# A change to a kernel

A Trainium2 kernel in raw Bass. Each change is traced through the code before it is run; then its result is given, and at the end why.

## The kernel

This version passes the check below. Parts that the changes do not touch are left out, as marked.

~~~python
from contextlib import ExitStack
import concourse.bass as bass
from concourse import mybir
ALU = mybir.AluOpType
ACT = mybir.ActivationFunctionType
AX = mybir.AxisListType
F32 = mybir.dt.float32
F32R = mybir.dt.float32r
# ... lines 9 to 14 stand in the diff
    NE, _, FH = W1.shape
    KD = D // P
    KF = FH // P
    L = T // P
    MS = 4
    NM = L // MS
    assert NS == P and D == 512 and FH == 256 and L == 8 and T == P * L
    x_v = x.rearrange("b (c j) d -> b c j d", j=L)
    out_v = out.rearrange("b (c j) d -> b c j d", j=L)
    x1_dram = nc.dram_tensor("x1_scratch", [NB, T, D], F32).ap()
    x1_v = x1_dram.rearrange("b (c j) d -> b c j d", j=L)
    with ExitStack() as ctx:
        def sb(name, shape, dt=F32):
            return ctx.enter_context(nc.sbuf_tensor(name, shape, dt))
        def sem(name):
            return ctx.enter_context(nc.semaphore(name))
        def pair(name, cols):
            return sb(name + "_hi", [P, cols], F32R), sb(name + "_lo", [P, cols], F32R)
        s1_w = pair("s1w", KD * FH)
        s2_w = pair("s2w", KF * NS)
        b_w = pair("bw", KD * NS)
        c_w = pair("cw", D)
# ... lines 37 to 45 stand in the diff
        xin = sb("xin", [P, L, D])
        xres = sb("xres", [P, L, D])
        work = sb("work", [P, L, D])
        xT_hi = sb("xT_hi", [P, L, KD, P], F32R)
        xT_lo = sb("xT_lo", [P, L, KD, P], F32R)
        x2T_hi = sb("x2T_hi", [P, MS, KD, P], F32R)
        x2T_lo = sb("x2T_lo", [P, MS, KD, P], F32R)
        h1_hi = sb("h1_hi", [P, KF, MS * P], F32R)
        h1_lo = sb("h1_lo", [P, KF, MS * P], F32R)
        h2_hi = sb("h2_hi", [P, KF, MS * P], F32R)
        h2_lo = sb("h2_lo", [P, KF, MS * P], F32R)
# ... lines 57 to 60 left out
        hs_hi = sb("hs_hi", [P, 2, P], F32R)
        hs_lo = sb("hs_lo", [P, 2, P], F32R)
# ... lines 63 to 69 stand in the diff
        st6 = sb("st6", [P, 4, 6])
        mv1 = sb("mv1", [P, L, 2])
# ... lines 72 to 75 left out
        mvx = sb("mvx", [P, L, 2])
        rsx = sb("rsx", [P, L])
# ... lines 78 to 96 stand in the diff
                    ft_hi=L, sig_ok=NM * KF, s_ok=NM,
# ... lines 98 to 104 stand in the diff
        lo_pool = sem("weights_lo_pool")
        pw_mm = sem("pw_mm")
# ... lines 107 to 116 stand in the diff
            "pr", "h", "hr", "hr1", "y", "acc")}
        def body_at(name, b, i=0):
            k = BODY[name]
            return b * k + (k if k == 16 else i + 1)
# ... lines 121 to 128 left out
        raw = {"s1": work_f[:, 0:KD * FH], "b": work_f[:, KD * FH:KD * (FH + NS)],
               "s2": u[:, MS:MS + KF, :].rearrange("p a b -> p (a b)"),
# ... lines 131 to 151 stand in the diff
        at = {k: apt[:, i, :] for i, k in enumerate(POW)}
        idx = {k: i for i, k in enumerate(POW)}
# ... lines 154 to 165 left out
        LAST_BANKS = dict(zip(range(MS, L), (TM[2], TM[0], *TR)))
        def z_bank(rep, j):
            return LAST_BANKS[j] if rep == NB else tm_bank(f"z{j}")
        def ft_bank(rep, j):
# ... lines 170 to 181 stand in the diff
        def slot(ring, name):
            size, order = ring
# ... lines 184 to 197 left out
        def fm_bank(name):
            return FM[slot(FM_RING, name)]
        def tr_bank(name):
            return TR[slot(TR_RING, name)]
        def hf_row(name):
            return hf[:, slot(HF_RING, name), :]
        def wait_free(eng, ring, name, b, rep, freed):
            prev, back = before(ring, name, rep)
            if prev is None:
                return
            batch_of = b + (back + shift(prev))
            item = int(prev[1]) if len(prev) == 2 else KF * int(prev[1]) + int(prev[2])
            sem_name = freed[prev[0]]
# ... lines 211 to 219 stand in the diff
        q_h = [work[:, 5, i * FH:(i + 1) * FH].rearrange("p (f n) -> p f n", n=P) for i in range(2)]
        q_small = work[:, 6, :]
        q_mv, q_rs, q_d = q_small[:, 0:2], q_small[:, 2:3], q_small[:, 3:4]
        q_lg, q_mx, q_pr = q_small[:, 8:16], q_small[:, 16:24], q_small[:, 24:24 + NE]
        q_wr = xres[:, 0, 0:KD * NE].rearrange("p (k n) -> p k n", n=NE)
# ... lines 225 to 227 left out
        q_w2 = [rows(xin, 2).rearrange("p (k n) -> p k n", n=D), rows(xin, 6).rearrange("p (k n) -> p k n", n=D)]
        q_s1 = rows(xres, 2).rearrange("p (k n) -> p k n", n=FH)
        q_s2 = rows(xres, 4).rearrange("p (k n) -> p k n", n=D)
        x1_t = x1_dram.rearrange("b t d -> (b t) d")
        out_t = out.rearrange("b t d -> (b t) d")
        def take(eng, name, n=1):
            eng.wait_ge(EDGE[name], n)
            eng.sem_inc(EDGE[name], -n)
        def if_routed(eng):
            eng.wait_ge(flag_ok, 1)
# ... lines 238 to 240 left out
        def _(eng):
            def load(name, src, n):
                eng.dma_start(raw[name] if name in ("c", "r") else kt(raw[name], n), src).then_inc(w_ld[name], 16)
# ... lines 244 to 249 left out
            eng.dma_start(PA, A).then_inc(w_ld["a"], 16)
            eng.dma_start(at[1], AT).then_inc(w_ld["a"], 16)
            eng.dma_start(ident[:, :], eye).then_inc(w_ld["a"], 16)
            load("s1", tiles(s1T), FH)
            eng.wait_ge(lo_pool, LO_POOL["constants"])
            for row, src, dst in BIAS_ROWS:
                eng.dma_start(dst[row:row + 1, :], src[None, :]).then_inc(w_ld["bias"], 16)
            load_x(0, 1)
            load("b", tiles(BwT), NS)
            load("s2", tiles(s2T), NS)
            with nc.allow_non_contiguous_dma(reason="bias columns"):
                eng.dma_start(b_col[:, 0:2], s1b.rearrange("(k p) -> p k", p=P)).then_inc(w_ld["small"], 16)
                eng.dma_start(b_col[:, 2:3], s2b.rearrange("(k p) -> p k", p=P)).then_inc(w_ld["small"], 16)
                eng.dma_start(b_col[:, 3:4], Bb.rearrange("(k p) -> p k", p=P)).then_inc(w_ld["small"], 16)
            load("g", tiles(gwT), D)
            load("d", tiles(DwT), D)
            load("c", CwT, D)
# ... lines 267 to 274 stand in the diff
                    for m in range(NM):
                        load_x(b + 1, m)
                if rep == 0:
                    eng.wait_ge(lo_pool, LO_POOL["d"])
                for m in range(NM):
                    js = slice(m * MS, (m + 1) * MS)
                    if rep > 0:
                        if m == NM - 1:
# ... lines 283 to 285 left out
                        if m < NM - 1:
# ... lines 287 to 311 left out
            with if_routed(eng):
# ... lines 313 to 316 left out
                with eng.Fori(0, NT) as t:
                    eng.dma_start(q_x1, x1_t[bass.ts(t, P), :]).then_inc(EDGE["x_in"], 16)
# ... lines 319 to 326 left out
                    eng.dma_start(out_t[bass.ts(t, P), :], q_o).then_inc(EDGE["o_st"], 16)
                    take(eng, "o_st", 16)
        @block.tensor
        def _(eng):
# ... lines 331 to 334 left out
            def power(i):
                if i == 0:
                    eng.wait_ge(w_ld["a"], 3 * 16)
# ... lines 338 to 340 left out
                eng.matmul(SC[:, 0:P], lhsT, rhs, start=True, stop=True).then_inc(pw_mm, 1)
            def scan_step(b, rep, i):
                if i == 0:
                    eng.wait_ge(S["u_ok"], prep_at("u_ok", b, NM - 1))
                else:
                    eng.wait_ge(S["scan_ok"], body_at("scan_ok", b, i - 1))
# ... lines 347 to 360 left out
                m.then_inc(S["scan_done"], 1)
            def G(b, rep, j, steps={}):
# ... lines 363 to 365 left out
                for k in range(KD):
                    m = mm3(ps, (xT_hi[:, j, k, :], xT_lo[:, j, k, :]),
                            [w[:, k * D:(k + 1) * D] for w in g_w], False, k == KD - 1)
                    if k == KD - 1:
                        m.then_inc(S["g_done"], 1)
                    if k in steps:
                        scan_step(b, rep, steps[k])
            def Y(b, rep, j):
# ... lines 374 to 379 left out
                eng.wait_ge(S["hs_hi_ok"], body_at("hs_hi_ok", b, j))
                eng.wait_ge(S["hs_lo_ok"], body_at("hs_lo_ok", b, j))
                mm3(ps, (hs_hi[:, j % 2, :], hs_lo[:, j % 2, :]), [w[:, :] for w in c_w], False, True)\
                    .then_inc(S["y_done"], 1)
# ... lines 384 to 387 left out
            def T(b, rep, j):
                wait_free(eng, TR_RING, f"t{j}", b, rep, TR_FREED)
                eng.wait_ge(S["xn2_ok"], body_at("xn2_ok", b, j))
                transposes(tr_bank(f"t{j}"), work[:, j, :]).then_inc(S["t_done"], 1)
# ... lines 392 to 398 left out
            def W1f(b, rep, m, f):
                name = f"w{m}{f}"
                i = b + shift(name)
                if f == 0:
                    eng.wait_ge(S["t_hi"], body_at("t_hi", i, m * MS + MS - 1))
                    eng.wait_ge(S["t_lo"], body_at("t_lo", i, m * MS + MS - 1))
                wait_free(eng, FM_RING, name, b, rep, FM_FREED)
                for k in range(KD):
                    o = k * FH + f * P
# ... lines 408 to 428 stand in the diff
                if s == 0:
                    eng.wait_ge(S["h2hi_ok"], body_at("h2hi_ok", i, KF * m + KF - 1))
                    eng.wait_ge(S["h2lo_ok"], body_at("h2lo_ok", i, KF * m + KF - 1))
                if rep < NB or j < MS + 2:
                    wait_free(eng, TM_RING, f"z{j}", b, rep, TM_FREED)
                else:
                    eng.wait_ge(S["t_lo"], body_at("t_lo", i, L - 1))
# ... lines 436 to 442 stand in the diff
                if f == 0:
                    eng.wait_ge(S["ft_hi"], prep_at("ft_hi", b + 1, m * MS + MS - 1))
                    eng.wait_ge(S["ft_lo"], prep_at("ft_lo", b + 1, m * MS + MS - 1))
                wait_free(eng, FM_RING, name, b, rep, FM_FREED)
                js = slice(m * MS, (m + 1) * MS)
                for k in range(KD):
                    o = k * FH + f * P
                    r = mm3(fm_bank(name)[:, :], [w[:, o:o + P] for w in s1_w],
                            (xT_hi[:, js, k, :], xT_lo[:, js, k, :]), k == 0, k == KD - 1)
                r.then_inc(S["h_done"], 1)
            def B(b, rep, m):
                js = slice(m * MS, (m + 1) * MS)
                wait_free(eng, FM_RING, f"b{m}", b, rep, FM_FREED)
# ... lines 456 to 459 left out
            def SG(b, rep, m):
                wait_free(eng, FM_RING, f"s{m}", b, rep, FM_FREED)
                ps = fm_bank(f"s{m}")[:, :]
                for f in range(KF):
                    hi, lo = [w[:, f * NS:(f + 1) * NS] for w in s2_w]
                    eng.wait_ge(S["h1hi_ok"], prep_at("h1hi_ok", b + 1, KF * m + f))
                    eng.matmul(ps, hi, h1_hi[:, f, :], start=(f == 0), stop=False)
                    eng.matmul(ps, lo, h1_hi[:, f, :], start=False, stop=False)
                    eng.wait_ge(S["h1lo_ok"], prep_at("h1lo_ok", b + 1, KF * m + f))
                    r = eng.matmul(ps, hi, h1_lo[:, f, :], start=False, stop=(f == KF - 1))
                r.then_inc(S["s_done"], 1)
            def tail_and_scan(b, rep):
# ... lines 472 to 479 left out
                W1f(*a, 1, 0)
                scan_step(*a, 2)
# ... lines 482 to 488 stand in the diff
                W2(*a, 5)
# ... lines 490 to 496 stand in the diff
            def body(b, rep):
                a = (b, rep)
# ... lines 499 to 533 left out
                if prep:
                    FT(*a, 6)
# ... lines 536 to 544 stand in the diff
                    W2(*a, 2)
                    H(*a, 1, 0)
# ... lines 547 to 550 left out
                    B(*a, 1)
# ... lines 552 to 561 stand in the diff
                    W2(*a, 2)
                    T(*a, 7)
                    W2(*a, 3)
            def parts_of(name, lo, lo_at):
                eng.wait_ge(hi_ok, HI[name])
# ... lines 567 to 609 left out
            eng.wait_ge(hi_ok, HI["g"])
# ... lines 611 to 619 stand in the diff
                body(b, 1)
            tail_and_scan(NB - 1, NB - 1)
# ... lines 622 to 629 stand in the diff
                for f in range(KF):
                    for k in range(KD):
                        r = eng.matmul(TM[0][:, f * P:(f + 1) * P], w1[:, k, f * P:(f + 1) * P], q_xT[:, k, :],
                                       start=(k == 0), stop=(k == KD - 1))
                r.then_inc(EDGE["h"], 1)
                take(eng, "hr")
                for f in range(KF):
                    r = eng.matmul(TM[1][:, :], q_h[1][:, f, :], w2[:, f, :], start=(f == 0), stop=(f == KF - 1))
                r.then_inc(EDGE["y"], 1)
                take(eng, "acc")
            with if_routed(eng):
                take(eng, "ws_in", 48)
                with eng.Fori(0, NT) as t:
# ... lines 643 to 647 left out
                    r.then_inc(EDGE["lg"], 1)
# ... lines 649 to 656 left out
        def _(eng):
            def high_part(name):
                load = "bias" if name in ("by", "bg") else name
                eng.wait_ge(w_ld[load], 16 * (len(BIAS_ROWS) if load == "bias" else 1))
                eng.activation(PARTS[name][0], raw[name], ACT.Copy).then_inc(hi_ok, 1)
            def copy_power(i):
                eng.wait_ge(pw_mm, i + 1)
                eng.activation(POWERS[i][0], SC[:, 0:P], ACT.Copy).then_inc(pw_cp, 1)
            def gate(b, rep, j):
                eng.wait_ge(S["g_done"], body_at("g_done", b, j))
# ... lines 667 to 669 left out
                elif rep == 0 and j in (0, 2, 3, 4):
                    eng.wait_ge(*{0: (lo_pool, LO_POOL["s1"]), 2: (lo_dve, LO_DVE["b"]), 3: (lo_pool, LO_POOL["c"]),
                                  4: (lo_pool, LO_POOL["f2"])}[j])
                eng.activation(work[:, j, :], tm_bank(f"g{j}")[:, :], ACT.Sigmoid).then_inc(S["gate_ok"], 1)
            def hs(b, rep, j):
                if j < L - 1:
                    eng.wait_ge(S["scan_ok"], body_at("scan_ok", b, 5 + j))
                if j >= 2:
                    eng.wait_ge(S["y_done"], body_at("y_done", b, j - 2))
                src = u[:, j, :] if j < L - 1 else carry[:, 1:P + 1]
                eng.activation(hs_hi[:, j % 2, :], src, ACT.Copy).then_inc(S["hs_hi_ok"], 1)
# ... lines 681 to 689 stand in the diff
                eng.wait_ge(S["ft_done"], prep_at("ft_done", b + 1, j))
                if rep >= 0:
                    eng.wait_ge(S["y_done"], body_at("y_done", b, j))
                eng.activation(xT_hi[:, j, :, :], ft_bank(rep, j)[:, :].rearrange("p (k n) -> p k n", n=P), ACT.Copy)\
                   .then_inc(S["ft_hi"], 1)
            def hidden(b, rep, m, f):
                name = f"w{m}{f}"
                i = b + shift(name)
                eng.wait_ge(S["w1_done"], body_at("w1_done", i, KF * m + f))
                wait_free(eng, HF_RING, name, b, rep, HF_FREED)
# ... lines 700 to 710 stand in the diff
                wait_free(eng, HF_RING, name, b, rep, HF_FREED)
                eng.activation(hf_row(name), fm_bank(name)[:, :], ACT.Sigmoid, bias=b_col[:, f:f + 1])\
                   .then_inc(S["sig_ok"], 1)
            def s_gate(b, rep, m):
                eng.wait_ge(S["s_done"], prep_at("s_done", b + 1, m))
                if m or rep >= 0:
                    eng.wait_ge(S["u_ok"], prep_at("u_ok", b + 1 if m else b, (m - 1) % NM))
                eng.activation(sg[:, :], fm_bank(f"s{m}")[:, :], ACT.Sigmoid, bias=b_col[:, 2:3])\
                   .then_inc(S["s_ok"], 1)
            def zn(b, rep, j):
                eng.wait_ge(S["z_nm"], body_at("z_nm", b + shift(f"z{j}"), j))
                eng.activation(work[:, j, :], z_bank(rep, j)[:, :], ACT.Identity, bias=nmz[:, j:j + 1],
                               scale=rsz[:, j:j + 1]).then_inc(S["zn_ok"], 1)
            def tail_and_scan(b, rep):
                a = (b, rep)
                tail = rep > 0
                gate(*a, 0)
                if tail:
                    hidden(*a, 1, 0)
# ... lines 730 to 736 stand in the diff
                    zn(*a, 5)
                hs(*a, 0)
                hs(*a, 1)
                if tail:
                    zn(*a, 6)
                gate(*a, 3)
                if tail:
                    zn(*a, 7)
            def body(b, rep):
# ... lines 746 to 767 left out
                t_hi(*a, 2)
# ... lines 769 to 771 left out
                t_hi(*a, 3)
# ... lines 773 to 778 left out
                    ft_hi(*a, 6)
# ... lines 780 to 786 stand in the diff
                    zn(*a, 1)
                    sig(*a, 1, 0)
                    t_hi(*a, 6)
# ... lines 790 to 792 left out
                    t_hi(*a, 7)
# ... lines 794 to 800 stand in the diff
                    zn(*a, 0)
                    t_hi(*a, 7)
                    zn(*a, 1)
                    zn(*a, 2)
            eng.wait_ge(lo_pool, LO_POOL["constants"])
# ... lines 806 to 809 left out
            high_part("s1")
# ... lines 811 to 820 left out
            eng.wait_ge(w_ld["small"], 3 * 16)
# ... lines 822 to 841 left out
            high_part("c")
            high_part("f1")
            sig(*a, 1, 1)
            copy_power(21)
            high_part("f2")
# ... lines 847 to 853 stand in the diff
                tail_and_scan(b, 1)
                body(b, 1)
            tail_and_scan(NB - 1, NB - 1)
            body(NB - 1, NB - 1)
# ... lines 858 to 867 stand in the diff
                take(eng, "h")
# ... lines 869 to 872 left out
            with if_routed(eng):
                with eng.Fori(0, NT) as t:
                    take(eng, "tr")
                    eng.activation(q_xT, TR[0][:, :].rearrange("p (k n) -> p k n", n=P), ACT.Copy).then_inc(EDGE["xt"], 1)
                    take(eng, "d")
                    eng.activation(q_d, q_d, ACT.Exp).then_inc(EDGE["e"], 1)
# ... lines 879 to 882 left out
        def _(eng):
            def link(ins):
                ins.then_inc(chain, 1)
                eng.wait_ge(chain, 1)
                eng.sem_inc(chain, -1)
# ... lines 888 to 890 left out
            def ln1_stats(n, j):
# ... lines 892 to 894 left out
                if j % MS == MS - 1:
                    m = j // MS
                    js = slice(m * MS, (m + 1) * MS)
                    eng.tensor_scalar(ve1[:, js], mv1[:, js, 1], EPS, None, ALU.add).then_inc(S["l1_var"], 1)
            def ln1_norm(n, j):
                eng.wait_ge(S["l1_rs"], prep_at("l1_rs", n, j // MS))
                eng.tensor_scalar(xin[:, j, :], xin[:, j, :], mv1[:, j, 0:1], rs1[:, j:j + 1],
                                  ALU.subtract, ALU.mult).then_inc(S["xn_ok"], 1)
            def scan_add(b, rep, i):
                eng.wait_ge(S["scan_done"], body_at("scan_done", b, i))
                if i == 0:
                    if rep > 0:
                        eng.wait_ge(S["hs_hi_ok"], body_at("hs_hi_ok", b - 1, L - 1))
# ... lines 908 to 914 left out
                r.then_inc(S["scan_ok"], 1)
            def hs_low(b, rep, j):
                eng.wait_ge(S["hs_hi_ok"], body_at("hs_hi_ok", b, j))
# ... lines 918 to 920 left out
            def attn(b, rep, j):
                eng.wait_ge(S["y_done"], body_at("y_done", b, j))
                eng.wait_ge(S["gate_ok"], body_at("gate_ok", b, j))
# ... lines 924 to 927 left out
                eng.tensor_scalar(rsv[:, j:j + 1], mvv[:, j, 1:2], EPS, None, ALU.add).then_inc(S["v_var"], 1)
            def attn_norm(b, rep, j):
                eng.wait_ge(S["v_rs"], body_at("v_rs", b, j))
                eng.tensor_scalar(work[:, j, :], work[:, j, :], mvv[:, j, 0:1], rsv[:, j:j + 1],
                                  ALU.subtract, ALU.mult).then_inc(S["vn_ok"], 1)
            def x1_stats(b, rep, j):
                eng.wait_ge(S["x1_ok"], body_at("x1_ok", b, j))
                stats(xres[:, j, :], 2, mvx[:, j, :])
                eng.tensor_scalar(rsx[:, j:j + 1], mvx[:, j, 1:2], EPS, None, ALU.add).then_inc(S["x1_var"], 1)
            def x1_norm(b, rep, j):
                eng.wait_ge(S["x1_rs"], body_at("x1_rs", b, j))
                eng.tensor_scalar(work[:, j, :], xres[:, j, :], mvx[:, j, 0:1], rsx[:, j:j + 1],
                                  ALU.subtract, ALU.mult).then_inc(S["xn2_ok"], 1)
# ... lines 941 to 943 left out
            def t_low(b, rep, j):
                eng.wait_ge(S["t_hi"], body_at("t_hi", b, j))
                low_of(x2T_lo[:, j % MS, :, :], tr_bank(f"t{j}"), x2T_hi[:, j % MS, :, :]).then_inc(S["t_lo"], 1)
# ... lines 947 to 949 left out
            def h1(b, rep, m, f):
# ... lines 951 to 953 left out
                eng.scalar_tensor_tensor(out=h, in0=fm_bank(name)[:, :], scalar=b_col[:, f:f + 1], in1=h,
                                         op0=ALU.add, op1=ALU.mult).then_inc(S["h1_ok"], 1)
                eng.wait_ge(S["h1_ok"], prep_at("h1_ok", b + 1, i))
                if m or rep >= 0:
                    eng.wait_ge(S["s_done"], prep_at("s_done", b + 1 if m else b, (m - 1) % NM))
                eng.tensor_copy(h1_hi[:, f, :], h).then_inc(S["h1hi_ok"], 1)
            def u_of(b, rep, m):
                eng.wait_ge(S["s_ok"], prep_at("s_ok", b + 1, m))
                eng.wait_ge(S["b_done"], prep_at("b_done", b + 1, m))
                if rep >= 0:
                    eng.wait_ge(S["hs_hi_ok"], body_at("hs_hi_ok", b, min(m * MS + MS - 1, L - 2)))
                js = slice(m * MS, (m + 1) * MS)
                eng.scalar_tensor_tensor(out=u[:, js, :].rearrange("p a b -> p (a b)"), in0=fm_bank(f"b{m}")[:, :],
                                         scalar=b_col[:, 3:4], in1=sg[:, :], op0=ALU.add, op1=ALU.mult)\
                   .then_inc(S["u_ok"], 1)
            def h2(b, rep, m, f):
                name = f"w{m}{f}"
                i = b + shift(name)
                eng.wait_ge(S["sq_ok"], body_at("sq_ok", i, KF * m + f))
                if m:
                    eng.wait_ge(S["w2_done"], body_at("w2_done", i, m * MS - 1))
# ... lines 975 to 989 stand in the diff
                stats(z_bank(rep, j)[:, :], 3, mvz[:, j, :])
                eng.tensor_scalar(rsz[:, j:j + 1], mvz[:, j, 1:2], EPS, None, ALU.add).then_inc(S["z_var"], 1)
            def z_shift(b, rep, j):
                i = b + shift(f"z{j}")
                eng.wait_ge(S["z_rs"], body_at("z_rs", i, j))
                eng.scalar_tensor_tensor(out=nmz[:, j:j + 1], in0=mvz[:, j, 0:1], scalar=-1.0, in1=rsz[:, j:j + 1],
                                         op0=ALU.mult, op1=ALU.mult).then_inc(S["z_nm"], 1)
            def tail_and_scan(b, rep):
                a = (b, rep)
                tail, prep = rep > 0, rep + 1 < NB
# ... lines 1000 to 1033 left out
                if tail:
# ... lines 1035 to 1039 left out
                if tail:
# ... lines 1041 to 1043 left out
                    ln1_stats(b + 1, 6)
                if tail:
# ... lines 1046 to 1053 stand in the diff
            def body(b, rep):
                a = (b, rep)
# ... lines 1056 to 1125 left out
                if prep:
# ... lines 1127 to 1129 left out
                    z_stats(*a, 1)
                    z_shift(*a, 0)
# ... lines 1132 to 1138 stand in the diff
                    z_shift(*a, 2)
                    z_stats(*a, 3)
# ... lines 1141 to 1144 left out
                else:
# ... lines 1146 to 1150 left out
                    t_low(*a, 6)
                    z_shift(*a, 0)
# ... lines 1153 to 1164 stand in the diff
                ln1_stats(0, j)
# ... lines 1166 to 1176 left out
            low_part(eng, "s2").then_inc(lo_dve, 1)
            eng.wait_ge(w_ld["small"], 3 * 16)
# ... lines 1179 to 1184 left out
            eng.wait_ge(hi_ok, HI["bg"])
            for row, _, raw_row in BIAS_ROWS:
                if row % 64:
                    dst = (bias_y if raw_row is brow else bias_g)[row:row + 1, :]
                    r = eng.tensor_tensor(dst, raw_row[row:row + 1, :], dst.bitcast(F32), ALU.subtract)
# ... lines 1190 to 1194 left out
            h1(*a, 1, 0)
            h1(*a, 1, 1)
# ... lines 1197 to 1232 stand in the diff
                eng.tensor_scalar(q_rs, q_mv[:, 1:2], EPS, None, ALU.add).then_inc(EDGE["var"], 1)
                take(eng, "rs")
                return eng.tensor_scalar(dst, src, q_mv[:, 0:1], q_rs, ALU.subtract, ALU.mult)
            with if_routed(eng):
                with eng.Fori(0, NT) as t:
                    take(eng, "x_in", 16)
                    routed_norm(q_xn, q_x1).then_inc(EDGE["xn"], 1)
                    take(eng, "lg")
                    link(eng.tensor_copy(q_lg, SC[:, 0:NE]))
                    link(eng.max(q_mx, q_lg))
                    eng.tensor_tensor(q_d, q_mx[:, 1:2], q_mx[:, 0:1], ALU.subtract).then_inc(EDGE["d"], 1)
# ... lines 1244 to 1248 left out
                    eng.memset(flag[:, 2:3], 0.0).then_inc(EDGE["pr"], 1)
# ... lines 1250 to 1258 left out
                    eng.tensor_tensor(q_o, q_xn, q_x1, ALU.add).then_inc(EDGE["o_ok"], 1)
        @block.gpsimd
        def _(eng):
            eng.memset(brow, 0.0)
            eng.memset(grow, 0.0)
            eng.memset(negh[:, :], -0.5).then_inc(lo_pool, 1)
            eng.wait_ge(lo_pool, LO_POOL["constants"])
# ... lines 1266 to 1277 left out
            def z_rs(b, j):
                eng.wait_ge(S["z_var"], body_at("z_var", b, j))
                power(rsz[:, j:j + 1], rsz[:, j:j + 1], 1).then_inc(S["z_rs"], 1)
            def x1(b, j):
# ... lines 1282 to 1285 left out
                eng.tensor_tensor(xres[:, j, :], work[:, j, :], xres[:, j, :], ALU.add).then_inc(S["x1_ok"], 1)
            def outs(b, j):
                eng.wait_ge(S["zn_ok"], body_at("zn_ok", b, j))
                eng.tensor_tensor(work[:, j, :], work[:, j, :], xres[:, j, :], ALU.add).then_inc(S["out_ok"], 1)
            def h1_low(n, m, f):
                name, i = f"h{m}{f}", KF * m + f
                eng.wait_ge(S["h1hi_ok"], prep_at("h1hi_ok", n, i))
                eng.tensor_tensor(h1_lo[:, f, :], hf_row(name), h1_hi[:, f, :].bitcast(F32),
                                  ALU.subtract).then_inc(S["h1lo_ok"], 1)
            def h2_low(b, m, f):
                name, i = f"w{m}{f}", KF * m + f
                eng.wait_ge(S["h2hi_ok"], body_at("h2hi_ok", b, i))
                eng.tensor_tensor(h2_lo[:, f, :], hf_row(name), h2_hi[:, f, :].bitcast(F32),
                                  ALU.subtract).then_inc(S["h2lo_ok"], 1)
            def tail(b, ln1):
# ... lines 1301 to 1347 left out
            low_part(eng, "s1").then_inc(lo_pool, 1)
            ln1_rs(0, 1)
            h1_low(0, 0, 0)
            h1_low(0, 0, 1)
# ... lines 1352 to 1358 stand in the diff
            body(0, 0)
            with eng.Fori(1, NB - 1) as b:
                tail(b - 1, b + 1)
                body(b, 1)
# ... lines 1363 to 1370 stand in the diff
                    power(q_rs, q_rs, 1).then_inc(EDGE["rs"], 1)
def kernel(**inputs):
# ... lines 1373 to 1394 left out
~~~

## The check

Each version is built for the chip and then run in the instruction-level simulator with its race detector on. The run must end, and the outputs must be finite and agree with the reference within bounds. A version can fail by a data race, a semaphore race, a deadlock, NaN or inf, wrong values, a read of memory that it has not written, or a refusal by the build. The simulator fills memory that was never written with NaN and refuses most reads of bytes that still belong to an earlier tile.

## Change 1, to the kernel above

~~~diff
--- before.py
+++ after.py
@@ -9,6 +9,7 @@
 I32 = mybir.dt.int32
 P = 128
 EPS = 1e-5
+ROUTE_GAP = 16.5
 def build(nc, x, A, AT, BwT, Bb, CwT, Cb, DwT, Db, s1T, s1b, s2T, s2b, gwT, gb, Ws1, Ws2, W1, W2, Wr, eye, out):
     NB, T, D = x.shape
     NS = A.shape[0]
@@ -37,9 +38,7 @@
         d_w = pair("dw", KD * D)
         g_w = pair("gw", KD * D)
         f1_w = pair("f1w", KD * FH)
-        RC = 2 * NE
-        f2_hi = sb("f2w_hi", [P, KD * RC + KF * D], F32R)
-        f2_lo = sb("f2w_lo", [P, KF * D], F32R)
+        f2_w = pair("f2w", KF * D)
         ones2 = sb("ones2", [P, P], F32R)
         bias_y = sb("bias_y", [P, D], F32R)
         bias_g = sb("bias_g", [P, D], F32R)
@@ -63,7 +62,6 @@
         POW = [1, 2, 3, 4, 5, 6, 7, 8, 16, 24, 32, 64, 96, 128, 256, 384, 512]
         apt = sb("apt", [P, len(POW), P])
         ident = sb("ident", [P, P])
-        comb = sb("comb", [RC, NE])
         b_col = sb("b_col", [P, 4])
         negh = sb("negh", [P, MS])
         first_sigmoid = sb("first_sigmoid", [P, 1])
@@ -78,19 +76,19 @@
         mvz = sb("mvz", [P, L, 2])
         rsz = sb("rsz", [P, L])
         nmz = sb("nmz", [P, L])
-        lgt = sb("lgt", [P, MS * NE])
-        mx8 = sb("mx8", [P, MS, 8])
-        dif = sb("dif", [P, NB * L])
+        wr = sb("wr", [P, KD, NE])
+        wr_gap = sb("wr_gap", [P, KD, NE, NE])
+        gap_max = sb("gap_max", [P, 1])
         flag = sb("flag", [P, 4])
         flag_i = sb("flag_i", [P, 1], I32)
         TR = [ctx.enter_context(nc.psum_tensor(f"TR{i}", [P, 512], F32)) for i in range(2)]
         TM = [ctx.enter_context(nc.psum_tensor(f"TM{i}", [P, 512], F32)) for i in range(3)]
         FM = [ctx.enter_context(nc.psum_tensor(f"FM{i}", [P, 512], F32)) for i in range(2)]
         SC = ctx.enter_context(nc.psum_tensor("SC", [P, 512], F32))
-        BODY = dict(g_done=L, scan_done=12, y_done=L, t_done=L, w1_done=NM * KF, r_done=NM, rt_done=NM, w2_done=L,
-                    gate_ok=L, hs_hi_ok=L, t_hi=L, relu_ok=NM * KF, sq_ok=NM * KF, lg_ok=NM, zn_ok=L,
+        BODY = dict(g_done=L, scan_done=12, y_done=L, t_done=L, w1_done=NM * KF, w2_done=L,
+                    gate_ok=L, hs_hi_ok=L, t_hi=L, relu_ok=NM * KF, sq_ok=NM * KF, zn_ok=L,
                     scan_ok=12, hs_lo_ok=L, v_ok=L, v_var=L, vn_ok=L, x1_var=L, xn2_ok=L, t_lo=L, h2hi_ok=NM * KF,
-                    z_var=L, z_nm=L, top_ok=NM,
+                    z_var=L, z_nm=L,
                     v_rs=L, x1_ok=L, x1_rs=L, h2lo_ok=NM * KF, z_rs=L, out_ok=L,
                     xres_ld0=16, xres_ld1=16, x1_st0=16, x1_st1=16, out_st0=16, out_st1=16)
         PREP = dict(ft_done=L, h_done=NM * KF, b_done=NM, s_done=NM,
@@ -98,7 +96,7 @@
                     l1_var=NM, xn_ok=L, ft_lo=L, h1_ok=NM * KF, h1hi_ok=NM * KF, u_ok=NM,
                     l1_rs=NM, h1lo_ok=NM * KF, xin_ld0=16, xin_ld1=16)
         S = {n: sem(n) for n in (*BODY, *PREP)}
-        w_ld = {n: sem("ld_" + n) for n in ("a", "comb", "small", "s1", "b", "s2", "bias", "g", "d", "c", "f1", "f2", "r")}
+        w_ld = {n: sem("ld_" + n) for n in ("a", "small", "s1", "b", "s2", "bias", "g", "d", "c", "f1", "f2", "r")}
         chain = sem("dve_chain")
         hi_ok = sem("weights_hi")
         lo_dve = sem("weights_lo_dve")
@@ -107,10 +105,8 @@
         pw_cp = sem("pw_cp")
         last_out = sem("last_outs")
         last_st = sem("last_stores")
-        exp_ok = sem("exp_ok")
-        chain_end = sem("chain_end")
-        flag_dve = sem("flag_dve")
-        flag_pool = sem("flag_pool")
+        gap_ok = sem("router_gap_squared")
+        gap_sum = sem("router_gap_summed")
         flag_ok = sem("flag_ok")
         EDGE = {n: sem("routed_" + n) for n in (
             "x_in", "o_ok", "o_st", "w_in0", "w_in1", "w_free", "ws_in", "var", "rs", "xn", "tr", "xt", "lg", "d", "e",
@@ -131,21 +127,16 @@
                "by": brow, "bg": grow,
                "g": xres_f[:, KD * D:2 * KD * D], "d": xres_f[:, 0:KD * D], "c": work_f[:, 3 * D:4 * D],
                "f1": work_f[:, 4 * D:4 * D + KD * FH], "f2": work_f[:, 6 * D:6 * D + KF * D],
-               "r": lgt[:, :]}
+               "r": wr[:, :, :]}
         BIAS_ROWS = [(0, Cb, brow), (32, Cb, brow), (64, Db, brow), (96, Db, brow), (0, gb, grow), (32, gb, grow)]
         def kt(ap, n):
             return ap.rearrange("p (k n) -> p k n", n=n)
-        R_hi = f2_hi[:, 0:KD * RC].rearrange("p (k c) -> p k c", c=RC)
-        F2H = f2_hi[:, KD * RC:]
         PARTS = {"s1": s1_w, "b": b_w, "s2": s2_w, "by": (bias_y, bias_y), "bg": (bias_g, bias_g), "g": g_w, "d": d_w,
-                 "c": c_w, "f1": f1_w}
+                 "c": c_w, "f1": f1_w, "f2": f2_w}
         PARTS = {n: (hi[:, :], lo[:, :]) for n, (hi, lo) in PARTS.items()}
-        PARTS["f2"] = (F2H, f2_lo[:, :])
-        PARTS["r"] = (R_hi[:, :, 0:NE], R_hi[:, :, NE:RC])
-        raw["r"] = kt(raw["r"], NE)
         HI = {n: i + 1 for i, n in enumerate(PARTS)}
         LO_DVE = {n: i + 1 for i, n in enumerate(["constants", "b", "s2", "biases"])}
-        LO_POOL = {n: i + 1 for i, n in enumerate(["constants", "s1", "g", "d", "c", "f1", "f2", "r"])}
+        LO_POOL = {n: i + 1 for i, n in enumerate(["constants", "s1", "g", "d", "c", "f1", "f2"])}
         def low_part(eng, name):
             eng.wait_ge(hi_ok, HI[name])
             return eng.tensor_tensor(PARTS[name][1], raw[name], PARTS[name][0].bitcast(F32), ALU.subtract)
@@ -170,12 +161,12 @@
             return FIRST_BANKS[j % len(FIRST_BANKS)] if rep < 0 else tr_bank(f"f{j}")
         TM_RING = (3, ["g0", "g1", "z4", "z5", "g2", "z6", "z7", "g3", "y0", "g4", "y1", "g5", "y2", "g6", "y3", "g7",
                        "y4", "y5", "y6", "y7", "z0", "z1", "z2", "z3"])
-        FM_RING = (2, ["w10", "w11", "r1", "h00", "h01", "b0", "s0", "w00", "w01", "r0", "h10", "h11", "b1", "s1"])
+        FM_RING = (2, ["w10", "w11", "h00", "h01", "b0", "s0", "w00", "w01", "h10", "h11", "b1", "s1"])
         TR_RING = (2, ["f0", "t0", "f1", "t1", "f2", "f3", "t2", "t3", "f4", "f5", "f6", "f7", "t4", "t5", "t6", "t7"])
-        HF_RING = (2, ["w10", "w11", "r1", "h00", "h01", "w00", "w01", "r0", "h10", "h11"])
+        HF_RING = (2, ["w10", "w11", "h00", "h01", "w00", "w01", "h10", "h11"])
         for size, order in (TM_RING, FM_RING, TR_RING, HF_RING):
             assert len(order) % size == 0
-        TAIL = {"w10", "w11", "r1", "z4", "z5", "z6", "z7"}
+        TAIL = {"w10", "w11", "z4", "z5", "z6", "z7"}
         PREPS = {"f", "h", "b", "s"}
         def shift(name):
             return -1 if name in TAIL else 1 if name[0] in PREPS else 0
@@ -211,9 +202,9 @@
             at = prep_at if sem_name in PREP else body_at
             eng.wait_ge(S[sem_name], at(sem_name, batch_of, item))
         TM_FREED = {"g": "gate_ok", "y": "v_ok", "z": "zn_ok"}
-        FM_FREED = {"w": "relu_ok", "r": "top_ok", "h": "h1_ok", "b": "u_ok", "s": "s_ok"}
+        FM_FREED = {"w": "relu_ok", "h": "h1_ok", "b": "u_ok", "s": "s_ok"}
         TR_FREED = {"t": "t_lo", "f": "ft_lo"}
-        HF_FREED = {"w": "h2lo_ok", "r": "rt_done", "h": "h1lo_ok"}
+        HF_FREED = {"w": "h2lo_ok", "h": "h1lo_ok"}
         NT = NB * L
         q_x1, q_xn, q_acc, q_o = (work[:, i, :] for i in range(4))
         q_xT = work[:, 4, :].rearrange("p (k n) -> p k n", n=P)
@@ -267,8 +258,6 @@
             load("f1", tiles(Ws1), FH)
             load("f2", tiles(Ws2), D)
             load("r", tiles(Wr), NE)
-            for row in (0, NE):
-                eng.dma_start(comb[row:row + NE, :], eye[0:NE, 0:NE]).then_inc(w_ld["comb"], 16)
             def one_pass(b, rep):
                 if rep + 1 < NB:
                     eng.wait_ge(S["ft_done"], prep_at("ft_done", b, L - 1))
@@ -408,21 +397,13 @@
                     r = mm3(fm_bank(name)[:, :], [w[:, o:o + P] for w in f1_w],
                             (x2T_hi[:, :, k, :], x2T_lo[:, :, k, :]), k == 0, k == KD - 1)
                 r.then_inc(S["w1_done"], 1)
-            def R(b, rep, m):
-                wait_free(eng, FM_RING, f"r{m}", b, rep, FM_FREED)
+            def router_gap():
+                eng.wait_ge(gap_ok, 1)
+                eng.wait_ge(S["scan_ok"], body_at("scan_ok", NB - 1, BODY["scan_ok"] - 1))
                 for k in range(KD):
-                    w = f2_hi[:, k * RC:k * RC + P]
-                    eng.matmul(fm_bank(f"r{m}")[:, :], w, x2T_hi[:, :, k, :], start=(k == 0), stop=False)
-                    r = eng.matmul(fm_bank(f"r{m}")[:, :], w, x2T_lo[:, :, k, :], start=False, stop=(k == KD - 1))
-                r.then_inc(S["r_done"], 1)
-            def RT(b, rep, m):
-                i = b + shift(f"r{m}")
-                eng.wait_ge(S["lg_ok"], body_at("lg_ok", i, m))
-                lg = hf_row(f"r{m}")[0:RC, :]
-                for s in range(MS):
-                    r = eng.matmul(fm_bank(f"r{m}")[:, s * NE:(s + 1) * NE], lg[:, s * P:(s + 1) * P], comb[:, :],
-                                   start=True, stop=True)
-                r.then_inc(S["rt_done"], 1)
+                    m = eng.matmul(SC[:, P:P + NE * NE], ones2[:, :].bitcast(F32),
+                                   wr_gap[:, k, :, :].rearrange("p a b -> p (a b)"), start=(k == 0), stop=(k == KD - 1))
+                m.then_inc(gap_sum, 1)
             def W2(b, rep, j):
                 m, s = divmod(j, MS)
                 i = b + shift(f"z{j}")
@@ -436,7 +417,7 @@
                 for f in range(KF):
                     c = slice(s * P, (s + 1) * P)
                     r = mm3(z_bank(rep, j)[:, :], (h2_hi[:, f, c], h2_lo[:, f, c]),
-                            (F2H[:, f * D:(f + 1) * D], f2_lo[:, f * D:(f + 1) * D]), f == 0, f == KF - 1)
+                            [w[:, f * D:(f + 1) * D] for w in f2_w], f == 0, f == KF - 1)
                 r.then_inc(S["w2_done"], 1)
             def H(b, rep, m, f):
                 name = f"h{m}{f}"
@@ -482,7 +463,6 @@
                 W1f(*a, 1, 1)
                 scan_step(*a, 3)
                 G(*a, 1, {2: 4, 3: 5})
-                R(*a, 1)
                 scan_step(*a, 6)
                 W2(*a, 4)
                 scan_step(*a, 7)
@@ -490,7 +470,6 @@
                 G(*a, 2, {2: 8, 3: 9})
                 W2(*a, 6)
                 scan_step(*a, 10)
-                RT(*a, 1)
                 W2(*a, 7)
                 scan_step(*a, 11)
                 G(*a, 3)
@@ -536,9 +515,7 @@
                 if prep:
                     W1f(*a, 0, 1)
                     FT(*a, 7)
-                    R(*a, 0)
                     T(*a, 4)
-                    RT(*a, 0)
                     W2(*a, 0)
                     W2(*a, 1)
                     T(*a, 5)
@@ -552,10 +529,8 @@
                     SG(*a, 1)
                 else:
                     W1f(*a, 0, 1)
-                    R(*a, 0)
                     T(*a, 4)
                     T(*a, 5)
-                    RT(*a, 0)
                     W2(*a, 0)
                     T(*a, 6)
                     W2(*a, 1)
@@ -611,9 +586,8 @@
             eng.wait_ge(lo_pool, LO_POOL["g"])
             eng.wait_ge(lo_dve, LO_DVE["biases"])
             tail_and_scan(0, 0)
-            eng.wait_ge(w_ld["comb"], 2 * 16)
-            eng.wait_ge(hi_ok, HI["r"])
-            eng.wait_ge(lo_pool, LO_POOL["r"])
+            eng.wait_ge(hi_ok, HI["f2"])
+            eng.wait_ge(lo_pool, LO_POOL["f2"])
             body(0, 0)
             with eng.Fori(1, NB - 1) as b:
                 tail_and_scan(b, 1)
@@ -622,8 +596,7 @@
             body(NB - 1, NB - 1)
             for f in range(KF):
                 W1f(NB, NB, 1, f)
-            R(NB, NB, 1)
-            RT(NB, NB, 1)
+            router_gap()
             for j in range(MS, L):
                 W2(NB, NB, j)
             def routed_ffn(w1, w2):
@@ -681,9 +654,9 @@
             def t_hi(b, rep, j):
                 eng.wait_ge(S["t_done"], body_at("t_done", b, j))
                 if j == 0 and rep > 0:
-                    eng.wait_ge(S["r_done"], body_at("r_done", b - 1, NM - 1))
+                    eng.wait_ge(S["w1_done"], body_at("w1_done", b - 1, KF * NM - 1))
                 elif j % MS == 0 and j:
-                    eng.wait_ge(S["r_done"], body_at("r_done", b, j // MS - 1))
+                    eng.wait_ge(S["w1_done"], body_at("w1_done", b, KF * (j // MS) - 1))
                 eng.activation(x2T_hi[:, j % MS, :, :], tr_bank(f"t{j}")[:, :].rearrange("p (k n) -> p k n", n=P),
                                ACT.Copy).then_inc(S["t_hi"], 1)
             def ft_hi(b, rep, j):
@@ -700,11 +673,6 @@
                 eng.activation(hf_row(name), fm_bank(name)[:, :], ACT.Relu).then_inc(S["relu_ok"], 1)
                 eng.wait_ge(S["relu_ok"], body_at("relu_ok", i, KF * m + f))
                 eng.activation(hf_row(name), hf_row(name), ACT.Square).then_inc(S["sq_ok"], 1)
-            def lg(b, rep, m):
-                name = f"r{m}"
-                eng.wait_ge(S["r_done"], body_at("r_done", b + shift(name), m))
-                wait_free(eng, HF_RING, name, b, rep, HF_FREED)
-                eng.activation(hf_row(name)[0:RC, :], fm_bank(name)[0:RC, :], ACT.Copy).then_inc(S["lg_ok"], 1)
             def sig(b, rep, m, f):
                 name = f"h{m}{f}"
                 eng.wait_ge(S["h_done"], prep_at("h_done", b + 1, KF * m + f))
@@ -730,7 +698,6 @@
                     hidden(*a, 1, 1)
                 gate(*a, 1)
                 if tail:
-                    lg(*a, 1)
                     zn(*a, 4)
                 gate(*a, 2)
                 if tail:
@@ -780,7 +747,6 @@
                 if prep:
                     hidden(*a, 0, 1)
                     ft_hi(*a, 7)
-                    lg(*a, 0)
                     t_hi(*a, 4)
                     zn(*a, 0)
                     t_hi(*a, 5)
@@ -794,7 +760,6 @@
                     s_gate(*a, 1)
                 else:
                     hidden(*a, 0, 1)
-                    lg(*a, 0)
                     t_hi(*a, 4)
                     t_hi(*a, 5)
                     t_hi(*a, 6)
@@ -847,7 +812,6 @@
             copy_power(22)
             s_gate(*a, 1)
             copy_power(23)
-            high_part("r")
             tail_and_scan(0, 0)
             body(0, 0)
             with eng.Fori(1, NB - 1) as b:
@@ -858,10 +822,6 @@
             hidden(NB, NB, 1, 0)
             zn(NB - 1, NB - 1, 3)
             hidden(NB, NB, 1, 1)
-            lg(NB, NB, 1)
-            eng.wait_ge(S["top_ok"], body_at("top_ok", NB - 1, NM - 1))
-            eng.wait_ge(chain_end, 1)
-            eng.activation(dif[:, :], dif[:, :], ACT.Exp).then_inc(exp_ok, 1)
             for j in range(MS, L):
                 zn(NB, NB, j)
             def routed_ffn():
@@ -975,15 +935,17 @@
                 elif rep > 0:
                     eng.wait_ge(S["w2_done"], body_at("w2_done", i - 1, L - 1))
                 eng.tensor_copy(h2_hi[:, f, :], hf_row(name)).then_inc(S["h2hi_ok"], 1)
-            def top(b, rep, m):
-                i = b + shift(f"r{m}")
-                eng.wait_ge(S["rt_done"], body_at("rt_done", i, m))
-                link(eng.tensor_copy(lgt[:, :], fm_bank(f"r{m}")[:, 0:MS * NE]))
-                for s in range(MS):
-                    r = eng.max(mx8[:, s, :], lgt[:, s * NE:(s + 1) * NE])
-                r.then_inc(S["top_ok"], 1)
-                eng.wait_ge(S["top_ok"], body_at("top_ok", i, m))
-                link(eng.tensor_tensor(dif[:, bass.ds(i * L + m * MS, MS)], mx8[:, :, 1], mx8[:, :, 0], ALU.subtract))
+            def router_gap():
+                eng.wait_ge(w_ld["r"], 16)
+                link(eng.tensor_tensor(wr_gap[:, :, :, :], wr[:, :, :].unsqueeze(3).to_broadcast([P, KD, NE, NE]),
+                                       wr[:, :, :].unsqueeze(2).to_broadcast([P, KD, NE, NE]), ALU.subtract))
+                eng.tensor_tensor(wr_gap[:, :, :, :], wr_gap[:, :, :, :], wr_gap[:, :, :, :], ALU.mult)\
+                   .then_inc(gap_ok, 1)
+            def route_flag():
+                eng.wait_ge(gap_sum, 1)
+                link(eng.tensor_reduce(gap_max[:, :], SC[:, P:P + NE * NE], AX.X, ALU.max))
+                eng.tensor_scalar(flag_i[:, :], gap_max[:, :], ROUTE_GAP * ROUTE_GAP / D, None, ALU.is_ge)\
+                   .then_inc(flag_ok, 1)
             def z_stats(b, rep, j):
                 i = b + shift(f"z{j}")
                 eng.wait_ge(S["w2_done"], body_at("w2_done", i, j))
@@ -1046,8 +1008,6 @@
                     z_shift(*a, 7)
                 if prep:
                     ln1_stats(b + 1, 7)
-                if tail:
-                    top(*a, 1)
                 if prep:
                     for j in range(MS):
                         ln1_norm(b + 1, j)
@@ -1132,7 +1092,6 @@
                     x1_norm(*a, 7)
                     z_shift(*a, 1)
                     t_low(*a, 5)
-                    top(*a, 0)
                     h1(*a, 1, 0)
                     z_stats(*a, 2)
                     t_low(*a, 6)
@@ -1153,12 +1112,10 @@
                     z_stats(*a, 1)
                     t_low(*a, 7)
                     z_shift(*a, 1)
-                    top(*a, 0)
                     z_stats(*a, 2)
                     z_shift(*a, 2)
                     z_stats(*a, 3)
             eng.memset(carry[:, 0:1], 0.0)
-            eng.memset(flag[:, 0:1], 0.0)
             eng.memset(ones2[:, :].bitcast(F32), 1.0).then_inc(lo_dve, 1)
             a = (-1, -1)
             for j in range(MS):
@@ -1197,36 +1154,26 @@
             eng.wait_ge(pw_mm, 23)
             u_of(*a, 1)
             tail_and_scan(0, 0)
-            eng.wait_ge(lo_pool, LO_POOL["r"])
+            eng.wait_ge(lo_pool, LO_POOL["f2"])
             body(0, 0)
             with eng.Fori(1, NB - 1) as b:
                 tail_and_scan(b, 1)
                 body(b, 1)
+            router_gap()
             tail_and_scan(NB - 1, NB - 1)
             body(NB - 1, NB - 1)
             h2(NB, NB, 1, 0)
             z_shift(NB - 1, NB - 1, 3)
             h2(NB, NB, 1, 1)
-            top(NB, NB, 1)
-            eng.memset(flag[:, 1:2], 0.0).then_inc(chain_end, 1)
             for j in range(MS, L):
                 z_stats(NB, NB, j)
                 if j > MS:
                     z_shift(NB, NB, j - 1)
-            eng.wait_ge(exp_ok, 1)
-            eng.tensor_scalar(dif[:, :], dif[:, :], 1.0, None, ALU.add).then_inc(flag_dve, 1)
-            eng.wait_ge(flag_dve, 1)
-            eng.reciprocal(dif[:, :], dif[:, :]).then_inc(flag_dve, 1)
-            eng.wait_ge(flag_dve, 2)
-            eng.tensor_scalar(dif[:, :], dif[:, :], 1.0, None, ALU.is_ge).then_inc(flag_dve, 1)
-            eng.wait_ge(flag_dve, 3)
-            eng.tensor_reduce(flag[:, 0:1], dif[:, :], AX.X, ALU.max).then_inc(flag_dve, 1)
             z_shift(NB, NB, L - 1)
             for j in (L - 2, L - 1):
                 eng.wait_ge(S["zn_ok"], body_at("zn_ok", NB - 1, j))
                 eng.tensor_tensor(work[:, j, :], work[:, j, :], xres[:, j, :], ALU.add).then_inc(last_out, 1)
-            eng.wait_ge(flag_pool, 1)
-            eng.tensor_copy(flag_i[:, :], flag[:, 1:2]).then_inc(flag_ok, 1)
+            route_flag()
             def routed_norm(dst, src):
                 link(eng.bn_stats(st6[:, 0, :], src))
                 link(eng.bn_aggr(q_mv, st6[:, 0, :]))
@@ -1352,7 +1299,7 @@
             low_part(eng, "g").then_inc(lo_pool, 1)
             h1_low(0, 1, 0)
             h1_low(0, 1, 1)
-            for name in ("d", "c", "f1", "f2", "r"):
+            for name in ("d", "c", "f1", "f2"):
                 low_part(eng, name).then_inc(lo_pool, 1)
             ln1_rs(1, 0)
             ln1_rs(1, 1)
@@ -1363,8 +1310,6 @@
             tail(NB - 2, None)
             body(NB - 1, NB - 1)
             tail(NB - 1, None)
-            eng.wait_ge(flag_dve, 4)
-            eng.partition_all_reduce(flag[:, 1:2], flag[:, 0:1], P, bass.bass_isa.ReduceOp.max).then_inc(flag_pool, 1)
             with if_routed(eng):
                 with eng.Fori(0, 2 * NT) as t:
                     take(eng, "var")
~~~

### Trace

Step 1. The hunks in order.
- `ROUTE_GAP = 16.5` is added. `f2_hi`/`f2_lo` become `f2_w`, and the `RC` router columns go.
- `comb`, `lgt`, `mx8`, `dif` go; `wr`, `wr_gap`, `gap_max` arrive.
- `r_done`, `rt_done`, `lg_ok`, `top_ok`, `ld_comb`, `exp_ok`, `chain_end`, `flag_dve`, `flag_pool` go; `gap_ok`, `gap_sum` arrive.
- `raw["r"]` is now `wr`; `PARTS`, `HI`, `LO_POOL` lose `r`.
- `FM_RING` goes from 14 to 12 names, `HF_RING` from 10 to 8, and `TAIL` and the freed tables lose `r`.
- SP drops the `comb` loads. PE swaps `R`/`RT` for one `router_gap` into SC; `W2` reads `f2_w`; the wait before `body(0, 0)` is on `f2`.
- ACT: `t_hi` waits on `w1_done`; `lg`, the Exp and `high_part("r")` go.
- DVE: `top` and the `dif` chain become `router_gap` and `route_flag`. Pool drops the `r` low part and the all-reduce.

Step 2. Space. `q_lg` is 8 wide and receives `SC[:, 0:NE]`, so NE = 8 is taken. In bytes per partition: weight pairs 67584; `ones2` and biases 4608; `xin`/`xres`/`work` 49152; `xT` 32768; `x2T` 16384; `h1`, `h2` 16384; `hs` 2048; `apt` 8704; `ident` 512. The four omitted declarations fit `hf` 4096, `sg` 2048, `u` 4096 and `carry` 516, as their uses suggest. Small statistics and flags come to about 600. New: 128 + 1024 + 4 = 1156. The sum is about 210656, against about 208 KiB in the Trainium skill's SBUF page. It fits, with those four shapes inferred.

Step 3. Does `wr` hold data before its read? `load("r", tiles(Wr), NE)` takes `raw[name]` directly for `r`, now `wr[:, :, :]`, shape [128, 4, 8]. `kt` was formerly applied to `raw["r"]` to reach that same shape. DVE has `eng.wait_ge(w_ld["r"], 16)`, one DMA and one full increment. `wr` has no other writer.

Step 4. Operands of the subtraction. in0 has free dims (KD, NE, NE) with steps (8, 1, 0); in1 has (8, 0, 1); the output is contiguous. Three free dims each, partitions from dim 0, both inputs start at partition 0. The result is linked through `chain` before the in-place square, so the same-engine read-after-write has its semaphore. The square increments `gap_ok`.

Step 5. The matmul. `ones2[:, :].bitcast(F32)` is [128, 128], memset to 1.0 before `lo_dve`, which PE awaits through `LO_DVE["biases"]`. The moving operand is fp32 [128, 64]. The output `SC[:, 128:192]` lies inside one 2 KiB bank. k = 0 has start, k = 3 has stop. Every partition receives the sum over 512 rows of the squared gap.

Step 6. Can SC still be in use by the scan or DVE? PE waits for `scan_ok` at `body_at(..., NB - 1, 11)` = (NB-1)*12 + 12, the last possible value. DVE's last scan read is then complete and no accumulation group is open. `copy_power` reads on ACT ended in the prologue, ahead of ACT's later work that feeds these scans. No collision is visible.

Step 7. The flag. `route_flag` waits `gap_sum` 1, reduces the 64 written columns to `gap_max`, links, and writes `flag_i` as int32 0 or 1 with `flag_ok`. Routed PE writes to `SC[:, 0:NE]` come only after `flag_ok`, hence after the reduce. Unwritten columns are never read.

Step 8. Does the test preserve meaning? A normalized row has norm at most sqrt(512), so a logit difference is at most sqrt(D)*||wa-wb||. The flag fires at 16.5. The old value 1/(1+exp(-g)) reaches 1.0 only when exp(-g) is about 2^-24, g about 16.64. The new test is therefore conservative: it can send more inputs down the routed path, but with the margin of 0.14 it does not miss one that needs it.

Step 9. FM ring by hand. Slots are now w10 0, w11 1, h00 0, h01 1, b0 0, s0 1, w00 0, w01 1, h10 0, h11 1, b1 0, s1 1. Predecessors: h00 after w10 (`relu_ok`), h01 after w11, b0 after h00, s0 after h01, w00 after b0, w01 after s0, h10 after w00, h11 after w01, b1 after h10, s1 after h11, then w10 after b1 and w11 after s1. Each awaits an equal or earlier event than before. 12 % 2 = 0. `before` is left out; its inputs remain consistent with the issue order printed.

Step 10. HF ring: h00 after w10 and h01 after w11 (`h2lo_ok`), w00 after h00 and w01 after h01 (`h1lo_ok`), h10 after w00, h11 after w01. `h2_low` waits `h2hi_ok`, so both readers are finished when `h2lo_ok` rises. No slot is overwritten early, and no later event than before is required, which leaves no new cycle.

Step 11. `x2T` reuse. The readers are now only `W1f`. For j = 4 the wait is item KF*1-1 = 1, value b*4 + 2: both f of m = 0. For j = 0, rep > 0, it is item 3 of b-1, value 4b: both f of the tail. `t_low` follows `t_hi`. Both counts are full.

Step 12. Setup. `HI["f2"]` stays 10 and `LO_POOL["f2"]` stays 7. PE waits both before the first `W2`. Does DVE's weaker wait let `work` rows 6 and 7 be overwritten while raw `f2` is read? Pool's `f2` low part itself follows the high part, so value 7 covers both readers.

Step 13. Removed transitive order. `flag_ok` formerly followed Pool's `tail(NB - 1, None)`; now it follows DVE alone. A routed load might meet a Pool `outs`. SP issues stores after the out sums, and routed DVE and PE begin on `take(eng, "x_in", 16)` and `take(eng, "ws_in", 48)`, which SP supplies. SP's final waits are left out, so this cannot be wholly closed. The other engines' first routed work still passes through SP.

Step 14. Deadlock. DVE `router_gap` waits only for a DMA. PE `router_gap` waits for work DVE completes inside `tail_and_scan(NB - 1, NB - 1)`. DVE's later `z_stats(NB, NB, j)` need `W2`, which follows on PE without depending on them. `gap_sum` rises before `route_flag`. No cycle.

Step 15. The riskiest new access is the write to the shared SC bank, closed by the wait on the last `scan_ok`. Smaller risks are the broadcast operands at build and the routed entry of step 13. No failure follows from printed lines, so a pass is the forecast.

Verdict before the run: it passes the check (chance of passing: 83 in 100).

### Result

The version passed the check. It also gave the right result on a Trainium2 chip.

## Why change 1 passed

A near version failed with a data race:

~~~text
PsumBankConflict: PSUM bank conflict (core 0): DVE READ(SC) and the earlier PE WRITE(SC) both use PSUM bank 7, partitions 0-31, and nothing orders them: the earlier instruction is PE instruction #3719 and engine DVE is only synchronized with PE instructions through #3703.
Prior Instruction I-1890 :  PE Matmult out=[dt.float32@SC_set+128:[[512, 128], [1, 64]]] in=[dt.float32@wr_gap_set+128:[[256, 128], [1, 64]], dt.float32@ones2_set:[[128, 128], [1, 128]]] start_tensor_calc=False stop_tensor_calc=False tile_size=(128, 128) tile_position=(0, 0) 
[cut]
~~~

From that version to this one:

~~~diff
--- before.py
+++ after.py
@@ -400,4 +400,5 @@
             def router_gap():
                 eng.wait_ge(gap_ok, 1)
+                eng.wait_ge(S["scan_ok"], body_at("scan_ok", NB - 1, BODY["scan_ok"] - 1))
                 for k in range(KD):
                     m = eng.matmul(SC[:, P:P + NE * NE], ones2[:, :].bitcast(F32),
@@ -593,8 +594,8 @@
                 body(b, 1)
             tail_and_scan(NB - 1, NB - 1)
-            router_gap()
             body(NB - 1, NB - 1)
             for f in range(KF):
                 W1f(NB, NB, 1, f)
+            router_gap()
             for j in range(MS, L):
                 W2(NB, NB, j)
~~~

The weak point is the shared PSUM bank. `router_gap` writes `SC[:, P:P + NE * NE]`, and DVE's `scan_add` reads scan results from `SC`. Disjoint columns do not help: by the Trainium skill's PSUM page, two engines on one bank and quadrant collide whatever the addresses.

In the near version `router_gap()` stood right after `tail_and_scan(NB - 1, NB - 1)` with only the `gap_ok` wait. The message names a PE write to `SC` at +128 reading `wr_gap`, and a DVE read of `SC` synchronized only through PE #3703, while the write is #3719. That read is likely the last scan add: `route_flag` waits for `gap_sum`, so its own read is ordered.

This version waits for `scan_ok` at `body_at("scan_ok", NB - 1, BODY["scan_ok"] - 1)`, that is (NB-1)*12 + 12. DVE increments it on the final scan operation, so that read has completed. The call also moved behind `body(NB - 1, NB - 1)`. There `Y` waits for `hs_hi_ok`, and `hs` for j = 6 waits for scan item 11, so the move alone likely orders the pair too. Each edit on its own was not run. In the reverse direction `gap_sum` orders the reduce after the matmuls. The rule is from the skill page and the message, the order from the code.

The trace in hindsight. The forecast was right, and step 6 decided it: it found the shared bank and the `scan_ok` wait.
Step 13, "now it follows DVE alone": false, since `route_flag` also waits for PE's `gap_sum`.
Step 14, "waits only for a DMA": false, since `link` also waits on DVE's own `chain`. Step 11, "The readers are now only `W1f`": false, since DVE's `t_low` also reads `x2T_hi` through `low_of`; `W1f` waits for `t_lo`, so the `w1_done` wait covers that reader too. None of these alters the finding.
The space total of 210656 and the ring predecessors recount correctly. Step 2 rested on left-out shapes, though the message's 64 columns confirm NE = 8. Step 13 rested on SP's left-out final waits, and step 14 on the left-out place of the scan adds. The simulator pass settles build, space and deadlock for the check; the separate correct chip run shows a working run there, not the absence of every race.

To carry over. When new matmuls borrow free columns of a PSUM bank that another engine still reads, check that PE waits for that engine's last read of the bank, not merely that the columns differ.
